# A change to a kernel

A Trainium2 kernel in raw Bass. Each change is traced through the code before it is run; then its result is given, and at the end why.

## The inputs

The reference program's inputs, by name, type and shape:

~~~text
x: float32 [3125, 128]
src: int32 [103125]
dst: int32 [103125]
L0_gnn_Wl1: float32 [128, 128]
L0_gnn_bl1: float32 [128]
L0_gnn_Wr1: float32 [128, 128]
L0_gnn_Wl2: float32 [128, 128]
L0_gnn_bl2: float32 [128]
L0_gnn_Wr2: float32 [128, 128]
L1_gnn_W_self: float32 [128, 128]
L1_gnn_b_self: float32 [128]
L1_gnn_W_neigh: float32 [128, 128]
L1_gnn_b_neigh: float32 [128]
L2_gnn_W_neigh1: float32 [128, 128]
L2_gnn_W_self1: float32 [128, 128]
L2_gnn_b_self1: float32 [128]
L2_gnn_W_neigh2: float32 [128, 128]
L2_gnn_W_self2: float32 [128, 128]
L2_gnn_b_self2: float32 [128]
L2_gnn_W_neigh3: float32 [128, 128]
L2_gnn_W_self3: float32 [128, 128]
L2_gnn_b_self3: float32 [128]
L3_gnn_Wq: float32 [128, 128]
L3_gnn_bq: float32 [128]
L3_gnn_Wk: float32 [128, 128]
L3_gnn_bk: float32 [128]
L3_gnn_Wv: float32 [128, 128]
L3_gnn_bv: float32 [128]
L3_gnn_Wo: float32 [128, 128]
L3_gnn_bo: float32 [128]
L3_gnn_gamma1: float32 [128]
L3_gnn_beta1: float32 [128]
L3_gnn_gamma2: float32 [128]
L3_gnn_beta2: float32 [128]
~~~

## The kernel

This version passes the check below. Parts that the changes do not touch are left out, as marked.

~~~python
from contextlib import ExitStack
import concourse.bass as bass
from concourse import mybir
F32 = mybir.dt.float32
BF16 = mybir.dt.bfloat16
I32 = mybir.dt.int32
ALU = mybir.AluOpType
ACT = mybir.ActivationFunctionType
AX = mybir.AxisListType
ENG = mybir.EngineType
P = 128
N = 3125
E = 103125
D = 128
H = 8
DH = D // H
NT = -(-N // P)
NP = NT * P
NA = 3136
# ... lines 20 to 23 left out
GB = 4
# ... lines 25 to 32 left out
TW = D + H
# ... lines 34 to 37 left out
AHEAD = 4
EARLY = 20
PAD_DST = 4096
PARTS = 3
YW = PARTS * D
PASSES = 7
X_IN = (0, 2, 3, 6)
X_OUT = (2, 3, 6)
S_IN = (1, 2, 3, 4, 5, 6)
# ... lines 47 to 56 stand in the diff
class Num:
    def __init__(self, c, k=None, m=2):
        self.c, self.k, self.m = c, k, m
# ... lines 60 to 63 left out
    def value(self, scale=1):
        return self.c * scale if self.k is None else self.k * (self.m * scale) + self.c * scale
    def slot(self, n=2):
        return self.c % n
    def count(self, engine, sem, held=None):
        if self.c > 0:
            engine.wait_ge(sem, self.value())
            if held is not None:
                engine.sem_inc(held, 1)
    def landed(self, engine, sems, held=None):
        if self.c >= 0:
            n = len(sems)
            turn = (self.c // n + 1) * 16
            engine.wait_ge(sems[self.slot(n)], turn if self.k is None else self.k * (self.m // n * 16) + turn)
            if held is not None:
                engine.sem_inc(held, 1)
class Chain:
    def __init__(self, engine, sem):
        self.engine, self.sem, self.steps, self.turned = engine, sem, 0, 0
    def start(self, ins):
        ins.then_inc(self.sem, 1)
        self.steps += 1
        return self.steps
    def wait(self, number):
        self.engine.wait_ge(self.sem, self.turned + number)
    def settle(self):
        self.engine.wait_ge(self.sem, self.turned + self.steps)
    def step(self, ins):
        self.start(ins)
        self.settle()
# ... lines 94 to 103 left out
        before = chain.steps
# ... lines 105 to 113 left out
        before = chain.steps
# ... lines 115 to 121 left out
def exists(dt, lag):
    assert lag < PEELED
    return dt.k is not None or 0 <= dt.c - lag < NT
def stage(do, dt, lag):
    if exists(dt, lag):
        do(dt - lag)
# ... lines 128 to 132 left out
def program(nc, t):
    with ExitStack() as ctx:
# ... lines 135 to 154 left out
        counts = ctx.enter_context(nc.sbuf_tensor("counts", [P, NT * NA + D], BF16))
# ... lines 156 to 164 left out
class Room:
    def __init__(self, whole, start=0):
        self.whole, self.at = whole, start
    def take(self, name, shape, dt=F32):
# ... lines 169 to 172 left out
        piece = self.whole[0:shape[0], self.at:self.at + units]
        self.at += units + -units % 16
        assert self.at <= NT * NA + D, name
        piece = piece if dt == BF16 else piece.bitcast(dt)
        names = "abcd"[:len(shape) - 1]
        return piece.rearrange(f"p ({' '.join(names)}) -> p {' '.join(names)}", **dict(zip(names[1:], shape[2:])))
def phase(nc, stack, tag="", clear=False):
    handles = []
    def sb(name, shape, dt=F32):
        return stack.enter_context(nc.sbuf_tensor(name + tag, shape, dt))
    def ps(name, n):
        return [stack.enter_context(nc.psum_tensor(f"{name}{i}{tag}", [P, 512], F32)) for i in range(n)]
    def sem(name):
        if not clear:
            return stack.enter_context(nc.semaphore(name + tag))
# ... lines 188 to 195 left out
def build_counts(nc, t, v, counts):
    SB = 2 * GB
    KW = NT * WP
    MID = KW // 2
    with ExitStack() as ctx:
# ... lines 201 to 217 left out
        left = [src_tile[:, 0:SB * P // 2].bitcast(BF16).rearrange("p (s n) -> p s n", s=SB), sb("left", [P, SB, P], BF16)]
# ... lines 219 to 222 left out
                 .rearrange("p (g h n c) -> p g h n c", g=2, h=2, c=4))
        square = key_low[:, :].bitcast(BF16)[:, 0:2 * SB * P].rearrange("p (g s n) -> p g s n", g=2, s=SB)
        STREAM = TB * UB
# ... lines 226 to 234 stand in the diff
        row_base = sb("row_base", [P, CR], I32)
        col_base = sb("col_base", [P, NC], I32)
        row_rel = src_low[:, NC // 2:NC].bitcast(BF16).rearrange("p (g e) -> p g e", g=CR)
# ... lines 238 to 243 left out
        cols = counts[:, 0:NT * NA].rearrange("p (t n) -> p t n", n=NA)
        rows_in, cols_in, starts_out, starts_in = sem("rows_in"), sem("cols_in"), sem("starts_out"), sem("starts_in")
        consts, start_ready, keys_ready = sem("consts"), sem("start_ready"), sem("keys_ready")
        right_ready, mm_done, column_sums = sem("right_ready"), sem("mm_done"), sem("column_sums")
# ... lines 248 to 251 left out
        zero_ready, first_zeroed, act_zeroed, zero_copied = (
            sem(n) for n in ("zero_ready", "first_zeroed", "act_zeroed", "zero_copied"))
        first_in = sem("first_in")
        ident_ready, flat_tested, all_tested, flag_read = (sem(n) for n in ("ident_ready", "flat_tested", "all_tested", "flag_read"))
        held = sem("held")
        block = ctx.enter_context(nc.Block())
        @block.sync
        def _(sp):
# ... lines 260 to 266 left out
            sp.dma_start(base_row[:, :], t["group_first"].rearrange("(a n) -> a n", a=1)).then_inc(bases_in, 16)
            sp.wait_ge(start_ready, 1)
            sp.dma_start(v.base.rearrange("(p g) -> p g", g=CR), start_i[:, :]).then_inc(starts_out, 16)
# ... lines 270 to 276 stand in the diff
            sp.dma_start(v.first_index[:, :], t["src_cols"][:, 0:(GS - 1) * GC]).then_inc(first_in, 16)
            sp.wait_ge(rel_out, 32)
            sp.wait_ge(first_in, 16)
        @block.gpsimd
        def _(pool):
            chain = Chain(pool, pool_steps)
            nc.gpsimd.memset(zero[:, :], 0.0).then_inc(zero_ready, 1)
            chain.step(nc.gpsimd.iota(iota_i[:, :], [[1, KW]], base=-MID, channel_multiplier=0))
# ... lines 285 to 291 stand in the diff
                nc.gpsimd.affine_select(out=v.ident[:, :], in_=v.ident[:, :], compare_op=ALU.not_equal, fill=1.0,
                                        base=0, pattern=[[-1, P]], channel_multiplier=1).then_inc(ident_ready, 1)
            def make_lanes():
# ... lines 295 to 311 left out
            def differences(g):
# ... lines 313 to 315 left out
                nc.gpsimd.tensor_tensor(square[:, g.slot(), :, :].rearrange("p (h c) n -> p h c n", h=2)[:, :, 0:BY_POOL, :],
                                        place.unsqueeze(1).unsqueeze(1).to_broadcast([P, 2, BY_POOL, P]),
                                        lows.unsqueeze(3).to_broadcast([P, 2, BY_POOL, P]), ALU.subtract).then_inc(diff_ready, 1)
# ... lines 319 to 327 left out
        def _(dve):
            chain = Chain(dve, dve_steps)
            nc.vector.memset(zeros_dve, 0.0).then_inc(first_zeroed, 1)
            dve.wait_ge(rows_in, 16)
            chain.step(nc.vector.tensor_reduce(start_f[:, :], dst_rows[:, :, :], AX.X, ALU.min))
            nc.vector.tensor_scalar(start_i[:, :], start_f[:, :], float(NA - WP), None, ALU.min).then_inc(start_ready, 1)
# ... lines 334 to 341 left out
            nc.vector.tensor_tensor(row_rel[:, :, :], dst_rows[:, :, :], row_base[:, :].unsqueeze(2).to_broadcast([P, CR, P]),
                                    ALU.subtract).then_inc(rel_ready, 1)
            nc.vector.tensor_tensor(col_rel[:, :], dst_cols[:, :], col_base[:, :], ALU.subtract).then_inc(rel_ready, 1)
# ... lines 345 to 381 left out
            def turn(k, last=False, flag=False):
                for j in range(UB // GB):
# ... lines 384 to 388 left out
                    _, first = nc.values_load_multi_w_load_instructions(
                        pair_starts[:, :, bass.ds(k * (UB // 2) + j * (GB // 2), GB // 2), 0], engines=(ENG.DVE,), min_val=0,
                        max_val=NA - WP, skip_runtime_bounds_check_because="bounded above by the min, below by the node numbers")
                    for i in range(GB):
                        q = Num(GB * j + i, k, UB)
                        (q + 1).count(dve, mm_done)
                        (q + 1).count(dve, column_sums)
                        window = cols[:, :, bass.ds(first[i % 2 * (GB // 2) + i // 2], WP)]
                        nc.vector.tensor_tensor(window, share[GB * j + i][:, 0:KW].rearrange("p (t w) -> p t w", w=WP), window,
                                                ALU.add).then_inc(column_sums, 1)
# ... lines 399 to 405 stand in the diff
            with dve.Fori(MID_TURN, FLAG_TURN) as k:
                turn(k)
            turn(FLAG_TURN, flag=True)
# ... lines 409 to 412 left out
        def _(act):
            act.wait_ge(zero_ready, 1)
            nc.scalar.activation(zeros_act, zero[:, :].to_broadcast([P, ends[3] - ends[2]]), ACT.Copy).then_inc(act_zeroed, 1)
# ... lines 416 to 428 left out
            def one_hot(g):
                act.wait_ge(squares_ready, g.value(3) + 3)
                if g.c > 1:
                    act.wait_ge(mm_done, (g - 1).value(GB))
                nc.scalar.activation(left[g.slot()][:, :, :], square[:, g.slot(), :, :], ACT.Relu, bias=one[:, :],
                                     scale=-1.0).then_inc(left_ready, 1)
            def step(g):
                two_squares(g + 1)
                one_hot(g)
                other_squares(g + 1)
# ... lines 439 to 448 left out
        def _(pe):
            def turn(k, flag=False):
                for j in range(UB // GB):
                    g = Num(j, k, UB // GB)
                    pe.wait_ge(right_ready, g.value() + 1)
# ... lines 454 to 458 left out
                    for i in range(GB):
                        if flag and j == 1 and i == GB - 1:
                            pe.wait_ge(flag_read, 1)
                        for c in (i // 2 * 2, i // 2 * 2 + 1):
                            ins = nc.tensor.matmul(share[j * GB + i][:, 0:KW], left[j][:, i % 2 * GB + c, :], right[:, j, i % 2, :, c],
                                                   start=c % 2 == 0, stop=c % 2 == 1)
                        ins.then_inc(mm_done, 1)
# ... lines 466 to 470 left out
def dense_layers(nc, t, v, counts, by_edge=False):
    RING = 4
    with ExitStack() as ctx:
        sb, ps, sem = phase(nc, ctx, "_by_edge" if by_edge else "", clear=by_edge)
        def sems(name, n=2):
            return [sem(f"{name}{i}") for i in range(n)]
        y3 = [sb("y_parts0", [P, NT, YW + 2], BF16), sb("y_parts1", [P, NT, YW], BF16)]
# ... lines 478 to 487 left out
        x_in = sb("x_in", [P, RING, D])
# ... lines 489 to 496 left out
        ys = sb("ys", [P, 2, 2 * D])
        rest = sb("rest", [P, D])
        stat = sb("stat", [P, RING, 24])
        z_bank, t_bank, d_bank = ps("z_bank", AHEAD), ps("t_bank", 2), ps("d_bank", 2)
        BN, MV, SS, FAC, CNT, SS2, NRM, CLIP, MAXN, RMAX, LOG1, LOG2, RSTD, NB, VE = (
            slice(0, 6), slice(6, 8), 8, 9, 10, 11, 12, 13, 14, 15, 16, 17, 18, 19, 20)
        w_in, w_q = sems("w_in"), sem("wq_in")
        s_ld, s_st, q_st, h_st = (sems(n) for n in ("s_ld", "s_st", "q_st", "h_st"))
        x_ld, x_st = (sems(n, RING) for n in ("x_ld", "x_st"))
# ... lines 506 to 508 left out
        x_ready, var_ready, rstd_ready, nb_ready = (sem(n) for n in ("x_ready", "var_ready", "rstd_ready", "nb_ready"))
        ss2_ready, norm_ready, clip_ready, fn_ready, fac_ready = (
            sem(n) for n in ("ss2_ready", "norm_ready", "clip_ready", "fn_ready", "fac_ready"))
        h_ready, t_done, hT_ready, d_done, ys_ready, y_ready, s_ready = (
            sem(n) for n in ("h_ready", "t_done", "hT_ready", "d_done", "ys_ready", "y_ready", "s_ready"))
        bias_summed, part_ready, qkv_ready = sem("bias_summed"), sem("part_ready"), sem("qkv_ready")
        z_ld, z_zeroed = (sems("z_ld"), sem("z_zeroed")) if by_edge else (None, None)
        z_in = counts[:, 0:4 * (YW + H)].bitcast(F32).rearrange("p (a n) -> p a n", a=2)
        dve_steps, act_steps, pool_steps, sp_steps = (sem(n) for n in ("p_dve", "p_act", "p_pool", "p_sp"))
        held = sem("held")
# ... lines 519 to 530 left out
        def sync_passes(sp, passes):
# ... lines 532 to 536 left out
            def load(p, dt):
# ... lines 538 to 543 left out
                if p in X_IN:
# ... lines 545 to 550 left out
                    sp.dma_start(x_in[:, k.slot(RING), :], rows(X_SRC[p], dt)).then_inc(x_ld[k.slot(RING)], 16)
# ... lines 552 to 562 left out
            def store_x(p, dt):
                if p in X_OUT:
                    k = nth(X_OUT, p, dt)
                    (k + 1).count(sp, x_ready, held)
                    sp.dma_start(rows(v.x[X_OUT.index(p)], dt), x_in[:, nth(X_IN, p, dt).slot(RING), :]).then_inc(x_st[k.slot(RING)], 16)
# ... lines 568 to 595 left out
            for p in passes:
                if p == 6:
                    sp.wait_ge(z_ready, NT * 5)
                    sp.dma_start(wq, t["L3_gnn_Wq"]).then_inc(w_q, 16)
                    sp.dma_start(bq, t["L3_gnn_bq"].partition_broadcast(P)).then_inc(w_q, 16)
                if p == passes[0] and p:
                    load(p, Num(0))
                def step(dt):
                    first = dt.k is None and dt.c == 0
                    if not (p == 0 and dt.k is None and dt.c < 2):
                        load_next(p, dt)
                    if p and first:
                        sp.wait_ge(d_done, NT * p)
                        sp.wait_ge(s_ready, NT * p)
                        if p < 6:
                            load_weights(p + 1)
                    stage(lambda d: store_x(p, d), dt, LAG[p][0] + 1)
                    stage(lambda d: store_h(p, d), dt, LAG[p][1] + 1)
                    stage(lambda d: store(p, d), dt, min(LAG[p][3] + 2, PEELED - 1))
                    stage(lambda d: store_queries(p, d), dt, PEELED - 1)
# ... lines 616 to 618 left out
            for sem_, n in ((s_st, nth(ALL, 6, Num(NT - 1))), (x_st, nth(X_OUT, 6, Num(NT - 1))), (h_st, Num(NT - 1)),
                            (q_st, Num(NT - 1))):
                for back in range(len(sem_)):
                    (n - back).landed(sp, sem_, held)
        def pool_passes(pool, passes):
# ... lines 624 to 664 left out
            for p in passes:
# ... lines 666 to 670 left out
                def step(dt):
                    new_x, norm, _, last = LAG[p]
                    if p < 6:
                        stage(lambda d: self_term(p, d), dt, last + 1)
                    stage(lambda d: h_norm(p, d), dt, norm)
                    stage(lambda d: deviation(p, d), dt, new_x)
                    stage(lambda d: sum_norm(p, d), dt, 0)
                over_tiles(chain, step, LAG[p][3] + 1)
        def tensor_passes(pe, passes):
# ... lines 680 to 686 left out
            def products(p, dt):
                n = nth(ALL, p, dt)
                (n + 1).count(pe, hT_ready)
                if p < 6:
                    (n - 1).count(pe, ys_ready)
# ... lines 692 to 697 stand in the diff
                if p == 6:
                    ins = nc.tensor.matmul(out_[:, 2 * D:3 * D], hT[:, n.slot(), :], wq, start=True, stop=True)
                ins.then_inc(d_done, 1)
            def bank(p, dt):
                return z_bank[nth(S_IN, p, dt).slot(AHEAD)]
            def product(p, dt, source):
                width = YW + 1 if p == 1 else YW
                return nc.tensor.matmul(bank(p, dt)[:, 0:width], counts[:, bass.ds(dt.value(P) + source * NA, P)],
                                        y3[(p - 1) % 2][:, source, 0:width], start=source == 0, stop=source == NT - 1)
            def source_for_first_tiles(d):
                (d + 1).count(pe, y_ready)
                for n in range(AHEAD):
                    nc.tensor.matmul(z_bank[n][:, 0:YW + 1], counts[:, bass.ds(d.value(NA) + n * P, P)],
# ... lines 711 to 724 stand in the diff
                    for n in range(AHEAD):
                        ins = product(1, Num(n), source)
                        if source == NT - 1:
                            ins.then_inc(z_ready, 1)
            def neighbour_sum(p, dt):
                k = nth(S_IN, p, dt)
                begun = dt.k is None and dt.c < AHEAD
                if by_edge:
                    (k - (AHEAD - 1)).count(pe, z_read)
                    half = (k.c // 2 + 1) * 32
                    pe.wait_ge(z_ld[k.slot()], half if k.k is None else k.k * (k.m // 2 * 32) + half)
# ... lines 736 to 738 left out
                    stage(lambda d: transpose(p, d), dt, TURNED[p])
                    stage(lambda d: products(p, d), dt, TURNED[p])
                    return
# ... lines 742 to 750 stand in the diff
                    ins = product(p, dt, source)
                    if source == NT - 1:
                        ins.then_inc(z_ready, 1)
                    if late:
                        for d, (turn, multiply) in enumerate(late):
                            if dt.c == AHEAD and source == turn:
                                transpose(p, Num(d))
# ... lines 758 to 771 stand in the diff
                        return
                    filling = dt.k is None and NT <= dt.c and 0 < p < 6 and not by_edge
                    if filling and dt.c == NT:
                        begin(p + 1, FILL[p][0])
                    stage(lambda d: transpose(p, d), dt, TURNED[p])
                    if filling:
                        begin(p + 1, FILL[p][1])
                    stage(lambda d: products(p, d), dt, TURNED[p])
                    if filling:
                        begin(p + 1, FILL[p][2])
                    if p == 0 and not by_edge:
# ... lines 783 to 790 stand in the diff
            act.wait_ge(consts, 1)
            if 0 in passes and not by_edge:
                chain.step(nc.scalar.activation(stat[:, 0, LOG1:LOG1 + 1], one[:, :], ACT.Ln))
            def col(n, i):
                return stat[:, n.slot(RING), i:i + 1]
            def turned(p, dt):
# ... lines 797 to 799 left out
                nc.scalar.activation(hT[:, n.slot(), :], t_bank[n.slot()][:, 0:P], ACT.Copy).then_inc(hT_ready, 1)
            def second(p, dt):
                n = nth(ALL, p, dt)
                if p < 6:
# ... lines 804 to 812 stand in the diff
                    if by_edge:
                        nth(ALL, p, dt - 1).count(act, y_ready)
                    else:
                        (dt - 2).landed(act, q_st)
                    nc.scalar.activation(q_part[:, dt.slot(), 0:D], qkv[:, dt.slot(), 2 * D:3 * D], ACT.Copy,
# ... lines 818 to 830 left out
            def next_h(p, dt):
# ... lines 832 to 844 left out
                if p in X_IN:
# ... lines 846 to 848 left out
                    ins = nc.scalar.activation(plain[:, n.slot(), :] if p == 2 else h_out, x_now, ACT.Relu, bias=col(n, NB),
                                               scale=col(n, RSTD))
                    if p != 2:
                        ins.then_inc(h_ready, 1)
# ... lines 853 to 862 left out
            def log_map(p, dt):
                n = nth(ALL, p, dt)
                h_out = h[:, n.slot(), :]
                if p == 2:
                    (dt + 1).count(act, fac_ready)
                    nc.scalar.activation(h_out, plain[:, n.slot(), :], ACT.Copy, scale=col(n, FAC)).then_inc(h_ready, 1)
# ... lines 869 to 881 stand in the diff
                    stage(lambda d: logs(p, d), dt, norm)
                    if p == 6:
                        stage(lambda d: query_part(p, d), dt, last + 2)
                    if not norm:
                        stage(lambda d: next_h(p, d), dt, norm)
                over_tiles(chain, step, LAG[p][3] + 2 * (p == 6))
        def vector_passes(dve, passes):
            chain = dve_chain
            def col(n, i):
                return stat[:, n.slot(RING), i:i + 1]
            def new_out(p, dt):
                n = nth(ALL, p, dt)
                this = out[:, n.slot(), :]
                if p:
                    k = nth(S_IN, p, dt)
                    z = z_bank[k.slot(AHEAD)]
                    k.count(dve, out_ready)
                    (k + 1).count(dve, z_ready)
                    inv_now = inv[:, bass.ds(dt.value(), 1)]
                    if p == 1:
                        chain.step(nc.vector.tensor_scalar(col(n, CNT), z[:, YW:YW + 1], 1.0, None, ALU.max))
                        chain.step(nc.vector.reciprocal(inv_now, col(n, CNT)))
                    nc.vector.tensor_reduce(z_sum[:, :], z[:, 0:YW].rearrange("p (k d) -> p d k", k=PARTS), AX.X,
                                            ALU.add).then_inc(z_read, 1)
                    (k + 1).count(dve, z_read)
                    k.landed(dve, s_ld)
                    if p in (1, 4, 5):
                        (n - 1).count(dve, h_ready)
                    nc.vector.scalar_tensor_tensor(this, z_sum[:, :], inv_now, s_in[:, k.slot(), :], ALU.mult,
                                                   ALU.add).then_inc(out_ready, 1)
            def new_x(p, dt):
                n = nth(ALL, p, dt)
                this = out[:, n.slot(), :]
                if p not in X_IN:
                    return
                k = nth(X_IN, p, dt)
                x_now = x_in[:, k.slot(RING), :]
                if p:
                    kx = nth(X_OUT, p, dt)
                    if p in NORMED:
                        (nth(NORMED, p, dt) + 1).count(dve, power_ready)
                    if p == 3:
                        nc.vector.tensor_scalar(col(n, CLIP), col(n, FAC), 15.0, None, ALU.min).then_inc(clip_ready, 1)
                        chain.step(nc.vector.reciprocal(col(n, RMAX), col(n, FAC)))
                        (nth(SCALED, p, dt) + 1).count(dve, fn_ready)
                        chain.step(nc.vector.tensor_tensor(col(n, FAC), col(n, LOG1), col(n, RMAX), ALU.mult))
                    if p == 6:
                        (nth(S_IN, p, dt) + 1).count(dve, out_ready)
                    k.landed(dve, x_ld)
                    if p == 6:
                        nc.vector.tensor_tensor(x_now, this, x_now, ALU.add).then_inc(x_ready, 1)
                    else:
                        nc.vector.scalar_tensor_tensor(x_now, this, col(n, FAC), x_now, ALU.mult, ALU.add).then_inc(x_ready, 1)
                    (kx + 1).count(dve, x_ready)
                else:
                    k.landed(dve, x_ld)
                chain.step(nc.vector.bn_stats(stat[:, n.slot(RING), BN], x_now))
                dve.sem_inc(held, 1)
                nc.vector.bn_aggr(stat[:, n.slot(RING), MV], stat[:, n.slot(RING), BN]).then_inc(var_ready, 1)
            def norm_bias(p, dt):
                if p not in X_IN:
                    return
                n = nth(ALL, p, dt)
                (nth(X_IN, p, dt) + 1).count(dve, rstd_ready)
                nc.vector.tensor_scalar(col(n, NB), col(n, MV.start), col(n, RSTD), -1.0, ALU.mult, ALU.mult).then_inc(nb_ready, 1)
            def log_argument(p, dt):
                n = nth(ALL, p, dt)
                if p == 2:
                    (dt + 1).count(dve, norm_ready)
                    nc.vector.tensor_scalar(col(n, CLIP), col(n, NRM), 1e-7, 1.0 - 1e-5, ALU.max, ALU.min).then_inc(clip_ready, 1)
                    chain.step(nc.vector.tensor_scalar(col(n, MAXN), col(n, NRM), 1e-7, None, ALU.max))
                    chain.step(nc.vector.reciprocal(col(n, RMAX), col(n, MAXN)))
# ... lines 954 to 959 left out
            def second(p, dt):
# ... lines 961 to 966 left out
                else:
                    part = [q_part[:, dt.slot(), i * D:i * D + D] for i in range(PARTS)]
                    (dt + 1).count(dve, part_ready)
                    chain.step(nc.vector.scalar_tensor_tensor(rest[:, :], qkv[:, dt.slot(), 2 * D:3 * D], float(DH) ** -0.5, part[0],
                                                              ALU.mult, ALU.subtract))
                chain.step(nc.vector.tensor_copy(part[1], rest[:, :]))
                nc.vector.tensor_tensor(part[2], rest[:, :], part[1], ALU.subtract).then_inc(y_ready, 1)
            def biased(p, dt):
                n = nth(ALL, p, dt)
                (n + 1).count(dve, d_done)
                (n - 2).landed(dve, s_st)
                if by_edge:
# ... lines 979 to 1000 stand in the diff
                        stage(lambda d: biased(p, d), dt, last + 1)
                over_tiles(chain, step, LAG[p][3] + 1 + 2 * (p == 6))
        def run(passes):
# ... lines 1004 to 1016 left out
def attention(nc, t, v, counts):
# ... lines 1018 to 1021 left out
    BN, MV, LOG, RSTD = slice(0, 6), slice(6, 8), 8, 9
    with ExitStack() as ctx:
# ... lines 1024 to 1034 left out
        h_in, x_in = room.take("h_in", [P, 2, D]), room.take("x_in", [P, 2, D])
# ... lines 1036 to 1045 left out
        stat = sb("a_stat", [P, 2, 12])
# ... lines 1047 to 1055 left out
        wide_ld, q_ld, h_ld, x_ld = ([sem(f"{n}{i}") for i in range(2)] for n in ("a_wide_ld", "a_q_ld", "a_h_ld", "a_x_ld"))
# ... lines 1057 to 1066 left out
        held = sem("a_held")
# ... lines 1068 to 1076 left out
        def over_steps(step, chain=None, per_turn=0):
# ... lines 1078 to 1090 left out
        def _(sp):
            sp.dma_start(src_cols[:, :], t["src_cols"]).then_inc(src_ld, 16)
            sp.dma_start(first_wide[:, :], t["group_first"].partition_broadcast(P)).then_inc(cols_ld, 16)
            def bases(pair, k=None):
                at = pair * 2 if k is None else k * 2 + pair * 2
                _, regs = nc.values_load_multi_w_load_instructions(
# ... lines 1097 to 1099 left out
            def load_wide(g):
                (g - 1).count(sp, spread_ready, held)
                sp.dma_start(rel_wide[:, g.slot(), :], v.rel_rows[bass.ds(g.value(GE), GE)].partition_broadcast(P)).then_inc(
                    wide_ld[g.slot()], 16)
            def load_queries(g, base):
                if g.c >= 2:
                    sp.wait_ge(q_done, (g - 1).value(GS))
                    sp.sem_inc(held, 1)
                sp.dma_start(queries[:, g.slot(), :], v.query_parts[bass.ds(base, P), :]).then_inc(q_ld[g.slot()], 16)
            def load_h(g, base):
                (g - 1).count(sp, h1_ready, held)
                sp.dma_start(h_in[:, g.slot(), :], v.h[bass.ds(base, P), :]).then_inc(h_ld[g.slot()], 16)
            def load_x(g, base):
                (g - 1).count(sp, res_ready, held)
                sp.dma_start(x_in[:, g.slot(), :], v.x[2][bass.ds(base, P), :]).then_inc(x_ld[g.slot()], 16)
            def store(g, base):
                (g + 1).count(sp, res_ready, held)
                if g.c >= 1:
                    sp.wait_ge(out_st, g.value(16))
                    sp.sem_inc(held, 1)
                sp.dma_start(t["out"][bass.ds(base, P), :], res[:, g.slot(), :]).then_inc(out_st, 16)
# ... lines 1121 to 1151 left out
        def _(pool):
# ... lines 1153 to 1155 left out
            def step(s, g, j):
                if sub(s):
                    (s - (RG - 2)).count(pool, index_ready, held)
                    (s - (RG - 1)).count(pool, msg_done, held)
                    (s - (LEAD_OF_GATHERS - 1)).count(pool, prod_done, held)
                    preloaded = s.k is None and s.c < RG - 1
                    for c in range(GC):
                        column = v.first_index[:, s.c * GC + c:s.c * GC + c + 1] if preloaded else index[:, j, c:c + 1]
                        nc.gpsimd.indirect_dma_start(rows_kv[:, j, c, :], None, v.kv,
                                                     bass.IndirectOffsetOnAxis(column, 0)).then_inc(gathered[j], 16)
# ... lines 1166 to 1178 left out
        def _(act):
# ... lines 1180 to 1189 left out
            def step(s, g, j):
                if sub(s):
                    (s + 1).count(act, clip_done)
                    (s - 2).count(act, agg_done)
                    nc.scalar.activation(msg[:, s.slot(3), :, D:TW], clipped[:, s.slot(), :].rearrange("p (c h) -> p c h", c=GC),
                                         ACT.Exp).then_inc(exp_done, 1)
                if sub(s):
                    (s + 1).count(act, turned)
                    nc.scalar.activation(pick[:, s.slot(3), :, :], p_bank[s.slot()][:, :].rearrange("p (c n) -> p c n", c=GC),
                                         ACT.Copy).then_inc(pick_done, 1)
                if sub(s + (RG - 1)):
                    stage_index(s + (RG - 1), (j - 1) % RG)
                g1, g2 = g - 1, g - 2
                ending = g.k is None and g.c == NG
                if j == (0 if ending else 2) and group(g1):
                    (g1 + 1).count(act, acc_done)
                    (g1 - 1).count(act, h1_ready)
                    nc.scalar.activation(total[:, g1.slot(), :], acc_bank[g1.slot()][:, 0:TW], ACT.Copy).then_inc(total_ready, 1)
                if j == 0 and group(g2):
                    (g2 + 1).count(act, t_done)
                    g2.count(act, c_done)
                    nc.scalar.activation(n2T[:, :], t_bank[:, 0:P], ACT.Identity, bias=beta2[:, :], scale=gamma2[:, :]).then_inc(n2T_ready, 1)
                if j == 3 and group(g1) and not by_power(g1):
                    rstd(g1, 0, var1, rstd1)
                if j == 4 and group(g1) and not by_power(g1):
                    rstd(g1, 1, var2, rstd2)
# ... lines 1216 to 1218 left out
        def _(pe):
# ... lines 1220 to 1222 left out
            def step(s, g, j):
                if sub(s):
# ... lines 1225 to 1228 left out
                    for c in range(GC):
                        for i in range(PARTS):
                            ins = nc.tensor.matmul(q_bank[s.slot()][:, c * P:c * P + P],
# ... lines 1232 to 1235 left out
                    for c in range(GC):
                        ins = nc.tensor.matmul(p_bank[s.slot()][:, c * P:c * P + P],
# ... lines 1238 to 1241 left out
                if sub(s2):
# ... lines 1243 to 1248 left out
                    for c in range(GC):
                        ins = nc.tensor.matmul(acc_bank[ga.slot()][:, 0:TW], pick[:, s2.slot(3), c, :], msg[:, s2.slot(3), c, :],
# ... lines 1251 to 1273 left out
        def _(dve):
# ... lines 1275 to 1337 left out
            def step(s, g, j):
                s1 = s - 1
                if sub(s):
                    turn = (s.c // RG + 1) * 16 * GC
                    dve.wait_ge(gathered[j], turn if s.k is None else s.k * (PAIR // RG * 16 * GC) + turn)
                    (s + 1).count(dve, q_done)
                    nc.vector.tensor_tensor(prod[:, :].rearrange("p (c d) -> p c d", c=GC), q_bank[s.slot()][:, :].rearrange("p (c d) -> p c d", c=GC),
                                            rows_kv[:, j, :, 0:D], ALU.mult).then_inc(prod_done, 1)
                    (s + 1).count(dve, prod_done)
                    nc.vector.tensor_reduce(score[:, s.slot(), :], prod[:, :].rearrange("p (n d) -> p n d", d=DH), AX.X,
                                            ALU.add).then_inc(sum_done, 1)
                if sub(s1):
                    (s1 + 1).count(dve, exp_done)
                    wide = msg[:, s1.slot(3), :, :]
                    nc.vector.tensor_tensor(wide[:, :, 0:D].rearrange("p c (h d) -> p c h d", h=H),
                                            rows_kv[:, (j - 1) % RG, :, D:2 * D].rearrange("p c (h d) -> p c h d", h=H),
                                            wide[:, :, D:TW].unsqueeze(3).to_broadcast([P, GC, H, DH]), ALU.mult).then_inc(msg_done, 1)
                if sub(s):
                    (s + 1).count(dve, sum_done)
                    nc.vector.tensor_scalar(clipped[:, s.slot(), :], score[:, s.slot(), :], -5.0, 5.0, ALU.max, ALU.min).then_inc(clip_done, 1)
                g1, g2 = g - 1, g - 2
                if j == 1 and group(g + 1):
                    spread_queries(g + 1)
                if j == 0 and group(g):
                    shift_nodes(g)
                ending = g.k is None and g.c == NG
                if j == (0 if ending else 3) and group(g1):
                    attended(g1)
                if j == (1 if ending else 2) and group(g2):
                    result(g2)
                if j == (2 if ending else 4) and group(g1):
                    first_norm(g1)
                if j == (3 if ending else 5) and group(g1):
                    second_norm(g1)
            over_steps(step, chain, 2 * 15)
            tail(step)
def add_by_edge(nc, t, v, sb, stack, tag, bank, table=None):
    attend = table is None
    _, _, sem = phase(nc, stack, f"_ge{tag}", clear=True)
# ... lines 1377 to 1387 left out
    same, before = sb("same", [P, P], dt), sb("before", [P, P])
    dup, count = sb("dup", [P, 1]), sb("count", [P, 1])
# ... lines 1390 to 1393 left out
    cols_in, consts, low_ready, zeroed, tables_ready, landed, row_in, staged = (sem(n) for n in ("cols_in", "consts", "low_ready", "zeroed", "tables_ready", "landed", "row_in", "staged"))
    got, clip_ready, exp_ready, msg_ready = (sem(n) for n in ("got", "clip", "exp", "msg"))
    summed, new_ready, dve_steps, pool_steps, held = (sem(n) for n in ("summed", "new", "dve", "pool", "held"))
# ... lines 1397 to 1404 left out
    with nc.Block() as block:
        @block.sync
        def _(sp):
# ... lines 1408 to 1422 left out
        def _(pool):
# ... lines 1424 to 1445 left out
        def _(act):
# ... lines 1447 to 1457 left out
        def _(pe):
# ... lines 1459 to 1467 left out
        def _(dve):
# ... lines 1469 to 1508 left out
def attention_by_edge(nc, t, v, work):
    with ExitStack() as ctx:
# ... lines 1511 to 1515 left out
        with ExitStack() as edge:
# ... lines 1517 to 1520 left out
            with nc.Block() as block:
                @block.sync
                def _(sp):
# ... lines 1524 to 1529 left out
                def _(dve):
# ... lines 1531 to 1535 left out
                def _(pe):
# ... lines 1537 to 1541 left out
                def _(act):
# ... lines 1543 to 1547 left out
def finish(nc, t, v, sums, tag=""):
    with ExitStack() as ctx:
        sb, ps, sem = phase(nc, ctx, tag)
        RING = 4
# ... lines 1552 to 1557 left out
        h_in, x_in = sb("f_h", [P, RING, D]), sb("f_x", [P, RING, D])
# ... lines 1559 to 1567 left out
        stat = sb("f_stat", [P, 2, RING, 12])
        BN, MV, VE, RSTD = slice(0, 6), slice(6, 8), 8, 9
        a_bank, b_bank, c_bank = ps("fa_bank", 2), ps("fb_bank", 2), ps("fc_bank", 2)
        w_in, consts = sem("f_w_in"), sem("f_consts")
        h_ld, x_ld, st = sems("f_h_ld"), sems("f_x_ld"), sems("f_st")
# ... lines 1573 to 1575 left out
        var_ready, rstd_ready = ([sem(f"f_{n}{i}") for i in range(2)] for n in ("var_ready", "rstd_ready"))
        dve_steps, pool_steps, act_steps, sp_steps = (sem(f"f_{n}") for n in ("dve", "pool", "act", "sp"))
        held = sem("f_held")
# ... lines 1579 to 1593 left out
            def step(dt):
                stage(load_h, dt, 0)
                stage(load_x, dt, 1)
                stage(store, dt, LAST)
# ... lines 1598 to 1626 left out
            def step(dt):
                stage(deviation(0), dt, FIRST)
                stage(scale, dt, SECOND + 1)
                stage(result, dt, LAST)
                stage(deviation(1), dt, SECOND)
# ... lines 1632 to 1650 left out
            def step(dt):
                stage(transpose_values, dt, 0)
                stage(transpose_normed, dt, SECOND + 1)
                stage(product, dt, SECOND + 1)
# ... lines 1655 to 1665 left out
            def step(dt):
                stage(relu, dt, LAST)
                stage(copy, dt, SECOND + 1)
# ... lines 1669 to 1761 left out
~~~

## The check

Each version is built for the chip and then run in the instruction-level simulator with its race detector on. The run must end, and the outputs must be finite and agree with the reference within bounds. A version can fail by a data race, a semaphore race, a deadlock, NaN or inf, wrong values, a read of memory that it has not written, or a refusal by the build. The simulator fills memory that was never written with NaN and refuses most reads of bytes that still belong to an earlier tile. The race detector takes semaphore waits and drains, with what follows from them, as order. Queue order serves between TensorE's matmuls and transposes, except in the row-tile case below; on another engine it does not order a compute instruction's write after an earlier compute instruction's read, whatever the distance. It also counts as data races, when nothing orders them, two engines on one PSUM bank and 32-partition quadrant, reads included; two matmuls from different row tiles of one tiling mode into one bank and quadrant; and two Pool instructions in which different Q7 cores both read or both write the same 16 partitions, the cores being counted from each operand's start partition. A wait on an engine's compute instruction covers its earlier compute instructions. Most reads of SBUF or PSUM bytes last written under another tensor's name are refused, padding included.

## Change 1, to the kernel above

~~~diff
--- before.py
+++ after.py
@@ -47,10 +47,11 @@
 NORMED = (1, 2, 3)
 LAG = {0: (0, 1, 0, 2), 1: (0, 1, 0, 3), 2: (1, 2, 3, 3), 3: (1, 2, 0, 2), 4: (0, 0, 0, 1), 5: (0, 0, 0, 1), 6: (0, 1, 0, 1)}
 SCALED = (2, 3)
-FILL = {1: (4, 5, 10), 2: (16, 4, 14), 3: (12, 4, 16), 4: (10, 4, 8), 5: (10, 4, 8)}
+FILL = {1: (4, 5, 10), 2: (16, 4, 14), 3: (12, 4, 16), 4: (16, 4, 20), 5: (16, 4, 20)}
 TURNED = {0: 2, 1: 3, 2: 3, 3: 2, 4: 1, 5: 1, 6: 2}
-TURN_AT = {1: (17, 24), 2: (20, 24), 3: (17, 24), 4: (17, 24), 5: (17, 24), 6: (6, 13)}
-LATE_TURNS = {1: ((14, 18), (22, 24)), 2: ((24, 24), (24, 24)), 3: ((24, 24), (24, 24), (24, 24))}
+TURN_AT = {1: (17, 24), 2: (20, 24), 3: (21, 24), 4: (17, 24), 5: (17, 24), 6: (6, 13)}
+LATE_TURNS = {1: ((14, 20), (22, 24)), 2: ((12, 18), (24, 24)), 3: ((16, 21), (24, 24), (24, 24))}
+LATE_TURN = 21
 EPS_LN = 1e-05
 class Scratch:
     pass
@@ -226,9 +227,10 @@
         key_b = src_cols[:, :].bitcast(BF16)[:, 0:NC]
         low_b = src_cols[:, :].bitcast(BF16)[:, NC:2 * NC]
         test = sb("test", [P, 2, NC], BF16)
-        words, ends = counts[:, :].bitcast(F32), (0, 3584, 6144, 22272, (NT * NA + D) // 2)
+        words, ends = counts[:, :].bitcast(F32), (0, 3584, 10752, 30208, (NT * NA + D) // 2)
         zeros_dve, zeros_copied, zeros_act, zeros_pool = (words[:, a:b] for a, b in zip(ends, ends[1:]))
         is_edge, col_over, pair_over = dst_cols[:, :].bitcast(F32), test[:, 1, :], pair_rel
+        ZERO_PIECES = 8
         MID_TURN, FLAG_TURN = 12, 20
         iota_i = test[:, 0, 0:2 * KW].bitcast(I32)
         worst = sb("worst", [P, 4])
@@ -270,7 +272,8 @@
             sp.wait_ge(starts_out, 16)
             sp.dma_start(starts[:, :], v.base.partition_broadcast(P)).then_inc(starts_in, 16)
             sp.wait_ge(first_zeroed, 1)
-            sp.dma_start(zeros_copied, zeros_dve[:, 0:ends[2] - ends[1]]).then_inc(zero_copied, 16)
+            for n in range(2):
+                sp.dma_start(zeros_copied[:, n * ends[1]:n * ends[1] + ends[1]], zeros_dve).then_inc(zero_copied, 16)
             sp.wait_ge(rel_ready, 2)
             sp.dma_start(v.rel_rows.rearrange("(p e) -> p e", p=P), src_low[:, NC // 2:NC].bitcast(BF16)).then_inc(rel_out, 16)
             sp.dma_start(v.rel_cols, col_rel[:, :]).then_inc(rel_out, 16)
@@ -285,7 +288,10 @@
             chain.step(nc.gpsimd.tensor_copy(iota_b[:, :], iota_i[:, :]))
             chain.step(nc.gpsimd.tensor_copy(iota_wide[:, :, :], iota_b[:, :].unsqueeze(2).to_broadcast([P, KW, 4])))
             nc.gpsimd.memset(one[:, :], 1.0).then_inc(consts, 1)
-            nc.gpsimd.memset(zeros_pool, 0.0).then_inc(column_sums, 2)
+            piece = (ends[4] - ends[3]) // ZERO_PIECES
+            for n in range(ZERO_PIECES):
+                ins = nc.gpsimd.memset(zeros_pool[:, n * piece:n * piece + piece], 0.0)
+            ins.then_inc(column_sums, 2)
             pool.wait_ge(keys_ready, 1)
             def make_ident():
                 chain.step(nc.gpsimd.memset(v.ident[:, :], 0.0))
@@ -399,7 +405,7 @@
             sides(Num(0))
             dve.wait_ge(first_zeroed, 1)
             dve.wait_ge(act_zeroed, 1)
-            dve.wait_ge(zero_copied, 16)
+            dve.wait_ge(zero_copied, 32)
             with dve.Fori(0, MID_TURN) as k:
                 turn(k)
             gather_fails()
@@ -692,6 +698,8 @@
                 else:
                     if dt.k is None and dt.c < 2:
                         pe.wait_ge(ys_ready, NT * 6)
+                    if dt.k is None and dt.c == 0:
+                        pe.wait_ge(w_q, 32)
                     (dt - 1).count(pe, qkv_ready)
                 out_ = d_bank[n.slot()]
                 ins = nc.tensor.matmul(out_[:, 0:2 * D], hT[:, n.slot(), :], weights[p % 2][:, :], start=True, stop=True)
@@ -711,14 +719,18 @@
                                      y3[0][:, bass.ds(d.value(), 1), 0:YW + 1].rearrange("p a d -> p (a d)"),
                                      start=d.k is None and d.c == 0, stop=False)
             begun_products = [0] * (PASSES + 1)
+            begun_sources = [[0] * AHEAD for _ in range(PASSES + 1)]
             def begin(p, number):
                 for i in range(begun_products[p], min(begun_products[p] + number, AHEAD * EARLY)):
-                    n, source = divmod(i, EARLY)
+                    source, n = (i, 0) if i < EARLY else divmod(i - EARLY, AHEAD - 1)
+                    n += i >= EARLY
                     if source == 0:
                         (nth(S_IN, p, Num(n)) - (AHEAD - 1)).count(pe, z_read)
+                    if i == 0:
                         pe.wait_ge(y_ready, NT * (p - 1) + EARLY)
                     product(p, Num(n), source)
                     begun_products[p] = i + 1
+                    begun_sources[p][n] = source + 1
             def finish_first_pass(first):
                 for source in range(first, NT):
                     pe.wait_ge(y_ready, source + 1)
@@ -742,9 +754,9 @@
                 if begun and p == 1:
                     return
                 late = LATE_TURNS.get(p, ()) if dt.k is None and dt.c <= AHEAD else ()
-                if not begun:
+                first = begun_sources[p][dt.c] if begun else 0
+                if first == 0:
                     (k - (AHEAD - 1)).count(pe, z_read)
-                first = EARLY if begun else 0
                 for source in range(first, NT):
                     if begun and dt.c == 0:
                         pe.wait_ge(y_ready, NT * (p - 1) + source + 1)
@@ -758,14 +770,12 @@
                             if dt.c == AHEAD and source == multiply:
                                 products(p, Num(d))
                         continue
-                    if source == max(first, TURN_AT[p][0]):
+                    if source == max(first, LATE_TURN if begun else 0, TURN_AT[p][0]):
                         stage(lambda d: transpose(p, d), dt, TURNED[p])
-                    if source == max(first + 4, TURN_AT[p][1]):
+                    if source == (NT - 1 if begun else max(first + 4, TURN_AT[p][1])):
                         stage(lambda d: products(p, d), dt, TURNED[p])
             for p in passes:
                 weights_landed(pe, p)
-                if p == 6:
-                    pe.wait_ge(w_q, 32)
                 def step(dt):
                     if p and (dt.k is not None or dt.c < NT):
                         neighbour_sum(p, dt)
@@ -783,8 +793,6 @@
                         stage(source_for_first_tiles, dt, PEELED - 1)
                 if p == 1 and not by_edge:
                     finish_first_pass(NT + TURNED[0] - PEELED + 1)
-                if p > 1 and not by_edge:
-                    begin(p, AHEAD * EARLY)
                 over_tiles(chain, step, TURNED[p])
         def scalar_passes(act, passes):
             chain = act_chain
@@ -804,9 +812,9 @@
                     (n + 1).count(act, d_done)
                     (n - 1).count(act, s_ready)
                     (n - 1).count(act, y_ready)
-                    chain.step(nc.scalar.activation(ys[:, n.slot(), :], d_bank[n.slot()][:, 0:2 * D], ACT.Copy))
                     nc.scalar.activation(y3[p % 2][:, bass.ds(dt.value(), 1), 0:D].rearrange("p a d -> p (a d)"),
-                                         ys[:, n.slot(), 0:D], ACT.Copy).then_inc(ys_ready, 1)
+                                         d_bank[n.slot()][:, 0:D], ACT.Copy)
+                    nc.scalar.activation(ys[:, n.slot(), :], d_bank[n.slot()][:, 0:2 * D], ACT.Copy).then_inc(ys_ready, 1)
             def query_part(p, dt):
                 if p == 6:
                     (dt + 1).count(act, qkv_ready)
@@ -869,13 +877,13 @@
             for p in passes:
                 def step(dt):
                     new_x, norm, log, last = LAG[p]
-                    if p in (0, 6):
+                    if p in (0, 1, 6):
                         stage(lambda d: turned(p, d), dt, TURNED[p])
                     stage(lambda d: log_map(p, d), dt, log)
                     if norm:
                         stage(lambda d: next_h(p, d), dt, norm)
                     stage(lambda d: tanh(p, d), dt, new_x)
-                    if p not in (0, 6):
+                    if p not in (0, 1, 6):
                         stage(lambda d: turned(p, d), dt, TURNED[p])
                     stage(lambda d: second(p, d), dt, last)
                     stage(lambda d: sum_squares(p, d), dt, 0)
@@ -979,22 +987,45 @@
                     (dt - 2).landed(dve, q_st)
                 chain.step(nc.vector.tensor_tensor(qkv[:, dt.slot(), 0:2 * D], d_bank[n.slot()][:, 0:2 * D], bias[p % 2][:, :], ALU.add))
                 nc.vector.tensor_tensor(qkv[:, dt.slot(), 2 * D:3 * D], d_bank[n.slot()][:, 2 * D:3 * D], bq, ALU.add).then_inc(qkv_ready, 1)
+            def input_step(dt):
+                last = LAG[0][3] + 1
+                if exists(dt, 0):
+                    dt.landed(dve, x_ld)
+                    seen = chain.start(nc.vector.bn_stats(stat[:, dt.slot(RING), BN], x_in[:, dt.slot(RING), :]))
+                if exists(dt, last):
+                    split = dt - last
+                    parts = [y3[0][:, bass.ds(split.value(), 1), i * D:i * D + D].rearrange("p a d -> p (a d)") for i in range(PARTS)]
+                    split.count(dve, y_ready)
+                    (split + 1).count(dve, ys_ready)
+                    left = chain.start(nc.vector.tensor_tensor(rest[:, :], ys[:, split.slot(), 0:D], parts[0], ALU.subtract))
+                if exists(dt, 0):
+                    chain.wait(seen)
+                    dve.sem_inc(held, 1)
+                    nc.vector.bn_aggr(stat[:, dt.slot(RING), MV], stat[:, dt.slot(RING), BN]).then_inc(var_ready, 1)
+                if exists(dt, last):
+                    chain.wait(left)
+                    second_part = chain.start(nc.vector.tensor_copy(parts[1], rest[:, :]))
+                stage(lambda d: norm_bias(0, d), dt, LAG[0][1])
+                if exists(dt, last):
+                    chain.wait(second_part)
+                    nc.vector.tensor_tensor(parts[2], rest[:, :], parts[1], ALU.subtract).then_inc(y_ready, 1)
             for p in passes:
                 if p == 6:
                     weights_landed(dve, p)
                     dve.wait_ge(w_q, 32)
                 def step(dt):
+                    if p == 0:
+                        input_step(dt)
+                        return
                     x, norm, log, last = LAG[p]
                     stage(lambda d: log_factor(p, d), dt, log)
-                    if p == 0:
-                        stage(lambda d: new_x(p, d), dt, x)
                     if norm > x:
                         stage(lambda d: norm_bias(p, d), dt, norm)
+                    stage(lambda d: new_out(p, d), dt, 0)
+                    stage(lambda d: log_argument(p, d), dt, norm)
                     if x:
                         stage(lambda d: new_x(p, d), dt, x)
-                    stage(lambda d: new_out(p, d), dt, 0)
-                    stage(lambda d: log_argument(p, d), dt, norm)
-                    if p and not x:
+                    if not x:
                         stage(lambda d: new_x(p, d), dt, x)
                     stage(lambda d: second(p, d), dt, last + 1 + 2 * (p == 6))
                     if p == 6:
~~~

### Trace

1. Hunks in order.
 - Constants: FILL[4], FILL[5], TURN_AT[3], LATE_TURNS change; LATE_TURN=21 is new.
 - Zeroing split `ends`, ZERO_PIECES=8 (`counts` as fp32 words).
 - SP copies zeros by two DMAs on `zero_copied`.
 - Pool zeroes in 8 memsets, `column_sums` += 2 on the last.
 - DVE waits `zero_copied` 32.
 - PE: the `w_q` wait moves into `products(6, 0)`.
 - `begin` goes tile 0 first, then source by source over tiles 1 to 3; `begun_sources` is new.
 - `neighbour_sum`: `first`, turn positions; the completing `begin(p, 80)` goes.
 - ACT `second`: part 0 straight from `d_bank`, then `ys`.
 - ACT pass 1 turns first in a step.
 - DVE: `input_step` for pass 0; `new_x` after `new_out` and `log_argument` for passes 2 and 3.

2. Zeroing. NT*NA+D = 25*3136+128 = 78528, so the last end is 39264. Pool has 39264-30208 = 9056 = 8*1132, no remainder. The copied part is 10752-3584 = 7168 = 2*3584; slices are [0,3584) and [3584,7168) of `zeros_copied`, each the size of `zeros_dve`. ACT's 19456 elements are under the 64K free-dim limit that the Trainium skill's ScalarE page gives. No word is left unzeroed.

3. Can DVE touch a piece too early? Two DMAs give 32 in all and the wait is 32, so both are complete. The eighth memset carries `column_sums` += 2; a wait on it covers the earlier seven. At q=0, `(q + 1).count(dve, column_sums)` waits for 1, which only Pool's increment can supply. All memsets start at partition 0, so each core keeps its own partitions. Closed.

4. ACT `second`. Part 0 has no increment; `ys` has `then_inc(ys_ready, 1)`. DVE reads part 0 and `ys` after `(split + 1).count(dve, ys_ready)`; the increment sits on the later instruction, so it covers both. PE overwrites `d_bank[n.slot()]` after ys_ready >= n-1, meaning tile n-2, again both reads. Overwriting `ys` is held by s_ready and y_ready >= n-1. Could the `y3[p % 2]` write meet old PE reads? Pass p-1 read that buffer; d_done of pass p comes after those matmuls, which complete in order. The chain step that went ordered only the `ys` read, which no longer exists. PSUM fp32 to SBUF bf16 is legal on ScalarE.

5. `input_step`, dt=0: x_ld, bn_stats starts; wait `seen`; bn_aggr. At dt=3, split=0: `left` starts after ys_ready >= 1. `rest` is overwritten at split=1 only after y_ready >= 1, the last reader of split 0. The copy waits `left`, part 2 waits `second_part`. Slot reuse: bn_stats(4) writes BN that bn_aggr(0) read; `chain.wait(seen)` at dt=1 waits an instruction later than bn_aggr(0), hence covers it. MV written at dt=4 against norm_bias(0) at step 1: the wait on `seen` of step 4 covers it. Three chain increments per tile, all from DVE, so no mixed waits.

6. Does bn_aggr(dt) behind ys_ready(dt-3) close a cycle? ACT second(dt-3) is at ACT step dt-1; ahead of it are turned(dt-3) and next_h(dt-2). next_h(dt-2) needs norm_bias(dt-2), DVE step dt-1, already issued. PE transposes dt-3 at its step dt-1. Nothing there needs var_ready(dt). Closed.

7. `begin` by hand, pass 2 begun in pass 1's flush (dt 25, 26, 27): 4+3*(5+10) = 49 products. i=0..19 go to n=0; i=20 gives divmod(0,3) = (0,0), n=1; i=48 gives (9,1), n=2. begun_sources[2] = [20,10,10,9]. Tile 1 resumes at source 10 with start=False: no source is missed or doubled. FILL[4] gives 40: [20,7,7,6]. Each bank starts with source 0 and its own z_read count; n=3 asks for the previous pass's tile 24, read in DVE step 24 before any flush product is needed. Banks differ per n, so start flags do not clear each other.

8. y order in `begin`: y_ready >= NT*(p-1)+20 is waited at i=0, and every begun source is at most 19. Sources 20 to 24 are waited one at a time at dt.c == 0; later tiles follow on the same queue. A bank with first == 0 takes the z_read wait in `neighbour_sum`. Tile 19's y in pass 2 is at DVE step 23, before PE's dt 25 needs it.

9. DVE order in pass 3: is there a cycle through tanh(dt-1)? new_x(dt-1) raises clip_ready after new_out(dt), which waits z_ready(dt). ACT step dt has next_h(dt-2), tanh(dt-1), then turned(dt-2). If PE ran products(dt-2) before z_ready(dt), it would hang. TURN_AT[3][1] = 24 = NT-1, and the code issues `ins.then_inc(z_ready, 1)` before the turn test, so z_ready(dt) comes first. The transpose at 21 needs only h(dt-2), from next_h(dt-2), ahead of tanh; its bias comes from norm_bias(dt-2), ahead of new_out(dt). Closed.

10. LATE_TURNS[3]: at dt=4 tile 0's products are at source 21, before z_ready(4). hT(0) is ACT step 2, behind tanh(1), behind DVE step 2's new_out(2); z(2) is done. Tiles 1 and 2 multiply at 24, after z(4); turned(2) needs tanh(3), DVE step 4, satisfied by z(4). Pass 2: tile 0 at (12,18) needs log_map(0), whose log_factor(0) opens DVE step 3, and DVE step 3 needs z(3). Pass 1: tile 0 at (14,20), tile 1's transpose at 22 needs next_h(1), ACT step 2. No cycle.

11. Pass 2, general tile: the transpose of dt-3 at source 20 needs log_map(dt-3), from log_factor(dt-3) first in DVE step dt. log_argument(dt-2) needs next_h(dt-2), after norm_bias(dt-2) in the same step. Neither needs new_x(dt-1). The bodies of h_norm, tanh and logs are left out.

12. Data hazards of the swap: new_out(dt) writes one slot of `out`, while new_x(dt-1) reads the other. The previous DVE reader, new_x(dt-2), was waited by `(kx + 1).count(dve, x_ready)` in step dt-1; its power_ready wait follows the norm computation on out(dt-2). `z_sum` is guarded by out_ready. Stat columns of log_argument and new_x sit in different ring slots.

13. Pass 1 on ACT: turned(dt-3) needs transpose(dt-3), whose h is from step dt-2. new_out(dt) asks for h of dt-2, ACT step dt-1, behind turned(dt-4), PE step dt-1. Closed.

14. `w_q`: products(6, Num(0)) is peeled, so k is None and c is 0; the wait precedes the first read of `wq`. SP needs z_ready >= 125, which pass 5 has given. Begun tiles place products at 24, after z_ready.

15. Weighing: the riskiest access is new_out before new_x in passes 2 and 3 together with products before z_ready. It is closed by TURN_AT[3][1] = 24 behind the z_ready increment, and by late tile 0 depending only on z up to 3. The unseen bodies leave some risk. The forecast is a pass.

Verdict before the run: it passes the check (chance of passing: 81 in 100).

### Result

The version passed the check.

## Why change 1 passed

A near version deadlocked:

~~~text
DeadlockException: Deadlock detected!
simulate(): machine quiescent with 6 timeline(s) still parked — deadlock:
  Core 0: PE waits for ACT, ACT waits for PE.
  The program has branches, so an instruction said to be still to come may never run.
  Core 0: PE is stuck at I-8480 (EventSemaphore, just before kernel.py:705): hT_ready (Sem136) is 150 and must be >= 151. ACT I-10525 (Activation, kernel.py:808) would add 1, but comes 1 instruction after I-10524, where ACT is stuck; 8 more instructions would add to it.
[cut]
~~~

From that version to this one:

~~~diff
--- before.py
+++ after.py
@@ -773,5 +773,5 @@
                     if source == max(first, LATE_TURN if begun else 0, TURN_AT[p][0]):
                         stage(lambda d: transpose(p, d), dt, TURNED[p])
-                    if source == max(first + 4, TURN_AT[p][1]) or (begun and source == NT - 1):
+                    if source == (NT - 1 if begun else max(first + 4, TURN_AT[p][1])):
                         stage(lambda d: products(p, d), dt, TURNED[p])
             for p in passes:
~~~

A begun tile in pass 6 is the tight place. The flush of pass 5 calls `begin` for 16+4+20 = 40 products, so `begun_sources[6]` is [20, 7, 7, 6]. At dt=2, `first` is 7 and TURNED[6] is 2, so tile 0 of pass 6 is transposed and multiplied during this sum.

The transpose fires at max(7, LATE_TURN 21, 6) = 21. In the passing version `source == (NT - 1 if begun else max(first + 4, TURN_AT[p][1]))` puts the products at 24, after it.

The near version also fired them at max(11, 13) = 13. PE then met `(n + 1).count(pe, hT_ready)` for n = 150, wanting 151, before it had issued the transpose that ACT's copy into `hT` needs. The message shows this: hT_ready is 150 and must be >= 151. ACT is parked just before the Activation that would add 1, likely waiting on the transpose. Had that wait passed, the `or` clause would have issued the products again at 24.

The rule comes from the code and the message: PE runs its queue in order, so a wait placed ahead of the transpose that feeds it never ends. The other changed paths close as well: the zeroing counts, `input_step`, and the `new_out` before `new_x` order.

On a chip. No chip run of this version is shown, and a pass in the simulator leaves that open.

The trace in hindsight. The forecast was right. Step 14 comes nearest to the deciding point with "Begun tiles place products at 24", but it uses this only for `w_q` and `z_ready`. No step sets the products at 24 against the transpose at 21 for `first` = 7 in pass 6, where TURN_AT[6][1] = 13 would have come too early. Step 7 gave the needed [20,7,7,6]. Step 15 instead ranked `new_out` before `new_x` as riskiest. The run settles the open doubts of steps 9 to 12 for the simulator. Those steps partly rested on left-out bodies, such as `tanh`, `h_norm` and `logs`.

To carry over. When a change lets a tile's accumulation resume at an earlier source and computes the transpose and product positions separately, evaluate both for every pass and every resumed tile. The product that waits on the transposed copy must come later on PE than the transpose, and must fire once.
